# A change to a kernel

A Trainium2 kernel in raw Bass. Each change is traced through the code before it is run; then its result is given, and at the end why.

## The inputs

From the reference program:

~~~python
kernel_name = 'mk_prb_d1_jaxref_r8_9cd6d6'
~~~

The reference program's inputs, by name, type and shape:

~~~text
L0_attn_x: float32 [32, 256, 128]
L0_attn_W_x: float32 [256, 128]
L0_attn_b_x: float32 [256]
L0_attn_W_g: float32 [256, 128]
L0_attn_b_g: float32 [256]
L0_attn_conv_w: float32 [256, 1, 3]
L0_attn_conv_b: float32 [256]
L0_attn_A_raw: float32 [256, 16]
L0_attn_B_ssm: float32 [256, 16]
L0_attn_C_ssm: float32 [256, 16]
L0_attn_W_dt: float32 [256, 128]
L0_attn_b_dt: float32 [256]
L0_attn_W_out: float32 [128, 256]
L0_attn_b_out: float32 [128]
L0_attn_ln_g: float32 [128]
L0_attn_ln_b: float32 [128]
L0_ffn_W1: float32 [8, 128, 512]
L0_ffn_b1: float32 [8, 512]
L0_ffn_W2: float32 [8, 512, 128]
L0_ffn_b2: float32 [8, 128]
~~~

## The kernel

This version passes the check below. Parts that the changes do not touch are left out, as marked.

~~~python
from contextlib import ExitStack
import concourse.bass as bass
from concourse import mybir
ALU = mybir.AluOpType
ACT = mybir.ActivationFunctionType
AX_X = mybir.AxisListType.X
F32 = mybir.dt.float32
F32R = mybir.dt.float32r
BF16 = mybir.dt.bfloat16
I32 = mybir.dt.int32
U32 = mybir.dt.uint32
P = 128
Q = 32
NQ = P // Q
FT = 256
EPS = 1e-5
SOFT = 20.0
DT_MIN, DT_MAX = 0.001, 2.0
ROUND = 12582912.0
def ssm_moe_layer(nc, x, W_x, b_x, W_g, b_g, conv_w, conv_b, A_raw, B_ssm, C_ssm, W_dt, b_dt,
                  W_out, b_out, ln_g, ln_b, W1, b1, W2, b2, out):
    B, L, D = x.shape
    H, S = A_raw.shape
    E, _, DFF = W1.shape
    assert D == P and H % P == 0 and DFF % P == 0 and L % P == 0
    NTOK = B * L
    NT = NTOK // P
    HB = H // P
    KB = DFF // P
    NC = L // Q
    BC = B * NC
    CH = 512
    NCH = NTOK // CH
    TPC = CH // P
    NG = P // NQ
    NPAIR = HB * NG // 2
    PPB = NG // 2
    MAXT = (NTOK + E * (FT - 1)) // FT
    ROWS = (MAXT + 4) * FT
    PIECES = [0, NT // 8, NT // 2, NT]
    QT = len(PIECES) - 1
    NACT = [6, 12, 23]
    XT8 = NT // 8
    GB = 4
    NGATE = B // GB
    FH = FT // P
    CUT = [0, 4, 6, 8, 10, 12, 14, 16]
    NF = len(CUT) - 1
    NYP = 8
    NLOW = 3
    with ExitStack() as ctx:
        def sb(name, shape, dt=F32):
            return ctx.enter_context(nc.sbuf_tensor(name, shape, dt))
        def sem(name):
            return ctx.enter_context(nc.semaphore(name))
        xs_dram = nc.dram_tensor("sorted_tokens", [ROWS, D], F32).ap()
        ys_dram = nc.dram_tensor("sorted_outputs", [ROWS, D], F32).ap()
        xn_dram = nc.dram_tensor("normalised_tokens", [NTOK, D], F32).ap()
        RA = sb("RA", [P, NTOK])
        RB = sb("RB", [P, HB, NTOK])
        RC = sb("RC", [P, HB, NTOK])
        XN = RA[:, :].rearrange("p (t d) -> p t d", d=D)
        UT = [RA[:, :].rearrange("p (g c) -> p g c", g=NG), RC[:, 0, :].rearrange("p (g c) -> p g c", g=NG)]
        YT = [RC[:, 1, :], RA[:, :]]
        INTRA = RB[:, 0, 0:NTOK // 2].rearrange("p (g m) -> p g m", m=2 * Q)
        NGRP = HB * NG
        INJ = RB[:, 1, 0:NGRP * NQ * S].rearrange("p (g m) -> p g m", m=NQ * S)
        READ = RB[:, 1, NGRP * NQ * S:NGRP * NQ * S + NPAIR * P].rearrange("p (r m) -> p r m", m=P)
        RR = sb("RR", [P, 7 * CH], F32R)
        NSLOT = 4
# ... lines 71 to 73 left out
        needr = sb("needr", [1, MAXT + 4], I32)
        xh = [RR[:, s * CH:(s + 1) * CH] for s in range(2)]
        xl = [RR[:, (2 + s) * CH:(3 + s) * CH] for s in range(2)]
        PW = RR[:, 4 * CH:4 * CH + 2 * 3 * HB * P].rearrange("p (v j m) -> p v j m", v=2, m=P)
        W1h = [RR[:, o * DFF:(o + 1) * DFF] for o in (0, 1, 4)]
        W1l = [RR[:, o * DFF:(o + 1) * DFF] for o in (2, 3, 5)]
        XT = sb("XT", [P, 2 * FT], F32R)
        XTX = sb("XTX", [P, 4 * FT])
        XTF, XSIN = XTX[:, 0:2 * FT], XTX[:, 2 * FT:4 * FT]
        NTT = MAXT + 3
        TEXP = 25
        assert TEXP < NTOK // FT
        AR = sb("AR", [P, 11 * CH])
        ZERO = AR[:, 0:2 * CH]
        mb = [AR[:, (2 + s) * CH:(3 + s) * CH] for s in range(2)]
        eb = [AR[:, (4 + s) * CH:(5 + s) * CH] for s in range(2)]
        junk = AR[:, 6 * CH:7 * CH]
        W2S = [AR[:, s * DFF:(s + 1) * DFF].rearrange("p (k d) -> p k d", k=KB) for s in range(3)]
        RAWX = sb("RAWX", [P, DFF])
        W1RAW = [AR[:, 3 * CH:4 * CH], AR[:, 9 * CH:10 * CH], AR[:, 10 * CH:11 * CH], RAWX[:, :]]
        def raw_slot(k):
            return k + 1 if k < 2 else 0 if k % 2 == 0 else 3
        def raw_loads(k):
            return sum(raw_slot(j) == raw_slot(k) for j in range(k + 1))
        HID = [AR[:, (4 + 2 * n) * CH:(6 + 2 * n) * CH].rearrange("p (k t) -> p k t", k=KB) for n in range(2)]
        YSB = AR[:, 8 * CH:9 * CH]
        TG = AR[:, 9 * CH:11 * CH]
        identity = sb("identity", [P, P])
        vrows = sb("vrows", [8 + E * KB, P])
        VC = sb("VC", [P, 8 + E * KB])
# ... lines 104 to 125 left out
        acc1 = sb("acc1", [P, HB, NCH])
        acc2 = sb("acc2", [P, HB, NCH])
        sumx = sb("sumx", [P, NCH])
        sumt = sb("sumt", [P, 1])
        dtv = sb("dtv", [P, HB, 2])
        mean = sb("mean", [P, NT])
        rstd = sb("rstd", [P, NT])
# ... lines 133 to 136 left out
        epst, softc, c15, rnd = (consts[:, n:n + 1] for n in range(4))
        cmask = sb("cmask", [P, B * NC], BF16)
        A32 = sb("A32", [P, NPAIR])
        AP2 = sb("AP2", [P, 2, NPAIR])
        half4 = sb("half4", [P, 2, NQ])
        half = sb("half", [P, 2])
        jv = sb("jv", [P, Q + 1])
        jr = sb("jr", [P, Q])
        VG = (1, 3, 11, 12, 13, 15)
        def scaled(g):
            by_v = sum(v <= g for v in VG)
            return g + 1 - by_v, by_v
        wmean = sb("wmean", [P, HB + 1])
        fs = [[sb(f"fs{n}_{k}", [P, 16]) for n in range(5)] for k in range(3)]
        o = [0]
        def carve(region, n, dt=F32):
            a = region[:, o[0]:o[0] + n]
            o[0] += n
            return a if dt == F32 else a.bitcast(dt)
        RC1 = RC[:, 1, :]
        WRAW = carve(RC1, (3 * HB + HB) * D).rearrange("p (j d) -> p j d", d=D)
        WT = carve(RC1, 3 * HB * P)
        WOP = carve(RC1, HB * P).rearrange("p (b h) -> p b h", b=HB)
        ST = carve(RC1, NT * 6).rearrange("p (t k) -> p t k", k=6)
# ... lines 161 to 163 left out
        OH = carve(RC1, E * NT // 2, BF16)
        PI = carve(RC1, E * NT)
        PA = carve(RC1, E * NT)
        ONE = carve(RC1, E * NT)
        NUL = carve(RC1, P // 2, BF16)
        ONEB = carve(RC1, P // 2, BF16)
# ... lines 170 to 175 left out
        EX = carve(RC1, NS2).rearrange("p (b s j) -> p b s j", b=HB, s=S)
        ER = carve(RC1, HB * S * Q).rearrange("p (b s j) -> p b s j", b=HB, s=S)
        KP = carve(RC1, HB * (2 * Q - 1)).rearrange("p (b j) -> p b j", b=HB)
        TA = carve(RC1, HB * (Q + 1) * Q)
        TB = carve(RC1, HB * (Q + 1) * Q)
        D0 = [AR[:, 0:2 * BC], RAWX[:, :]]
        SX = [AR[:, 2 * (n + 1) * BC:2 * (n + 2) * BC] for n in range(2)]
        NDUO = NPAIR // 2
        DPB = PPB // 2
        TB8 = 8
        NB8 = NT // TB8
        TC = TB8 * D
        def batch(region, k):
            return region[:, k * TC:(k + 1) * TC].rearrange("p (t d) -> p t d", d=D)
        NAR = NB8 // 2
        GA = [batch(AR[:, 3 * CH:], n) for n in range(NAR)] + [batch(RB[:, 0, NTOK // 2:], n) for n in range(NB8 - NAR)]
        TH = NTOK // 4
        VV = [batch(RB[:, 1, o4:], k) for o4 in (0, 2 * TH, TH, 3 * TH) for k in range(2)]
        assert NB8 == 8 and NG * P == NTOK // 2 and NG * NQ * S == NTOK // 4 and PPB * P == NTOK // 4
        PS = ctx.enter_context(nc.psum_tensor("PS", [P, 8, 512], F32))
        ps = [PS[:, n, :] for n in range(8)]
        XB = [batch(RC[:, 1, :], NB8 - NAR + n) for n in range(NAR - 1)] + [batch(XTX[:, :], 0)] + [batch(RB[:, 0, :], n) for n in range(NB8 - NAR)]
        def vpsum(t):
            return ps[(t // 4) % 8][:, (t % 4) * D:(t % 4 + 1) * D]
        def vv(t):
            return VV[t // TB8][:, t % TB8, :]
# ... lines 202 to 232 left out
        s_fily = sem("sorted_outputs_cleared")
# ... lines 234 to 258 left out
        s_asp = sem("a_softplus_input")
        s_asq = sem("a_softplus_done")
        s_earg = sem("exponents_ready")
        s_eexp = sem("decays_ready")
        s_jv = sem("iotas_ready")
        s_mat = sem("matrices_ready")
        s_w1 = [sem(f"w1_loaded_{s}") for s in range(4)]
        s_w2 = [sem(f"w2_loaded_{s}") for s in range(3)]
        s_ws = sem("w1_split")
        s_b2 = sem("b2_pair_ready")
        s_xs = sem("sorted_tile_loaded")
        s_tt = sem("sorted_tile_transposed")
        s_xtr = sem("sorted_tile_in_place")
# ... lines 272 to 299 left out
        ZR = 2 * CH // D
        XSR = ROWS // P
        NZ = -(-XSR // ZR)
        YR = (ROWS - NTOK) // P
        NY = -(-YR // ZR)
# ... lines 305 to 314 left out
        NSMALL = len(small)
        def slot(i):
            return bass.ds((i & 1) * FT, FT)
        def tile_of(region, i):
            return region[:, slot(i)].rearrange("p (h d) -> p h d", h=FH)
        def gate_cols(n):
            return slice(n * GB * L, (n + 1) * GB * L)
        def expert_bounds(eng):
            eng.wait_ge(s_bnd, 1)
            return [0, *nc.values_load_multi_w_load_instructions(tsi[0:1, :], engines=(eng.engine,), min_val=1, max_val=MAXT)[1]]
        block = ctx.enter_context(nc.Block())
        @block.sync
        def _(sp):
# ... lines 328 to 333 left out
            for n in range(NZ):
                w = min(ZR, XSR - n * ZR) * D
                sp.dma_start(xs_z[:, n * ZR * D:n * ZR * D + w], ZERO[:, 0:w]).then_inc(s_fill, 16)
            for n in range(NY):
                w = min(ZR, YR - n * ZR) * D
                sp.dma_start(ys_dram[NTOK:ROWS, :].rearrange("(p r) d -> p (r d)", p=P)[:, n * ZR * D:n * ZR * D + w],
                             ZERO[:, 0:w]).then_inc(s_fily, 16)
            for k in range(2):
                sp.dma_start(W1RAW[raw_slot(k)], W1[k]).then_inc(s_w1[raw_slot(k)], 16)
            sp.wait_ge(s_nrm, QT)
            sp.wait_ge(s_nra, QT)
            def store_xn(c):
                if c >= 2:
                    sp.wait_ge(s_xt[c % 2], c // 2)
                sp.dma_start(xn_v[:, c * TPC:(c + 1) * TPC, :], XN[:, c * TPC:(c + 1) * TPC, :]).then_inc(s_xnd, 16)
            def load_w1(k):
                sp.dma_start(W1RAW[raw_slot(k)], W1[k % E]).then_inc(s_w1[raw_slot(k)], 16)
            def load_w2(k):
                sp.dma_start(W2S[k % 3], W2[k % E].rearrange("(k p) d -> p k d", p=P)).then_inc(s_w2[k % 3], 16)
                sp.dma_start(b2s[:, k % 3, :], b2[k % E:k % E + 1, :].broadcast_to([P, D])).then_inc(s_w2[k % 3], 16)
            for c in range(6):
                store_xn(c)
# ... lines 356 to 361 left out
            def wait_rows(i):
                sp.wait_ge(s_ready, sp.value_load(needr[0:1, i], min_val=1, max_val=NT))
            def load_tile(t):
                for q in range(NQ):
                    part = xs_v[q][t] if isinstance(t, int) else xs_v[q][bass.ds(t, 1)].rearrange("o b k a -> b (o k) a")
                    sp.dma_start(XSIN[Q * q:Q * q + Q, slot(t)].rearrange("p (k a) -> p k a", a=Q), part).then_inc(s_xs, 16)
            wait_rows(slice(0, 1))
            load_tile(0)
            sp.wait_ge(s_fill, 16 * NZ)
            sp.wait_ge(s_fily, 16 * NY)
            for s in range(2):
                load_w2(s)
            wait_rows(slice(1, 2))
            sp.wait_ge(s_xs, 16 * NQ)
            load_tile(1)
            for c in range(12, NCH):
                store_xn(c)
            sp.wait_ge(s_tt, 1)
            wait_rows(slice(2, 3))
            sp.wait_ge(s_xs, 2 * 16 * NQ)
            load_tile(2)
            for hb in range(HB):
# ... lines 384 to 388 left out
            sp.wait_ge(s_tt, 2)
            wait_rows(slice(3, 4))
            sp.wait_ge(s_xs, 3 * 16 * NQ)
            load_tile(3)
            for g in range(E):
# ... lines 394 to 402 left out
                with sp.Fori(bounds[g], bounds[g + 1]) as i:
                    sp.wait_ge(s_xs, i * (16 * NQ) + 4 * 16 * NQ)
                    sp.sem_inc(s_step2, 1)
                    sp.wait_ge(s_tt, i + 3)
                    sp.sem_inc(s_step2, 1)
                    wait_rows(bass.ds(i + 4, 1))
                    sp.sem_inc(s_step2, 1)
                    load_tile(i + 4)
# ... lines 411 to 413 left out
                    sp.sem_inc(s_step2, 1)
                    sp.dma_start(ys_v[bass.ds(i, 1)].rearrange("o p h d -> p (o h) d"), tile_of(YSB, i)).then_inc(s_yst, 16)
            def load_x(n):
                sp.dma_start(XB[n], x_v[:, n * TB8:(n + 1) * TB8, :]).then_inc(s_xg[n], 16)
            def load_xn(n):
                sp.dma_start(VV[n], xn_v[:, n * TB8:(n + 1) * TB8, :]).then_inc(s_xr[n], 16)
            sp.wait_ge(s_xs, bounds[E] * (16 * NQ) + 4 * 16 * NQ)
            sp.sem_inc(s_step2, 1)
            sp.wait_ge(s_tt, bounds[E] + 3)
# ... lines 423 to 451 left out
        def _(pool):
            nc.gpsimd.memset(ZERO, 0.0).then_inc(s_zero, 1)
            nc.gpsimd.iota(jv[:, :], [[1, Q + 1]], base=0, channel_multiplier=0,
                           allow_small_or_imprecise_dtypes=True).then_inc(s_jv, 1)
            nc.gpsimd.iota(jr[:, :], [[-1, Q]], base=Q - 1, channel_multiplier=0,
                           allow_small_or_imprecise_dtypes=True).then_inc(s_jv, 1)
            nc.gpsimd.memset(identity[:, :], 0.0).then_inc(s_const, 1)
            nc.gpsimd.memset(NUL, 0.0).then_inc(s_const, 1)
            nc.gpsimd.memset(cmask[:, :], 1.0).then_inc(s_const, 1)
# ... lines 461 to 488 left out
            def prepare(g):
                pool.wait_ge(s_w2[g % 3], 32 * (g // 3 + 1))
                pool.wait_ge(s_w2[(g + 1) % 3], 32 * ((g + 1) // 3 + 1))
                if g >= 1:
                    pool.wait_ge(s_yad, bounds[g])
                nc.gpsimd.tensor_tensor(b2p[:, :], b2s[:, g % 3, :], b2s[:, (g + 1) % 3, :], ALU.add).then_inc(s_b2, 1)
                pool.wait_ge(s_b2, 3 * g + 1)
                nc.gpsimd.tensor_scalar(b2p[:, :], b2p[:, :], 0.5, 0.0, ALU.mult, ALU.add).then_inc(s_b2, 1)
                pool.wait_ge(s_b2, 3 * g + 2)
                pool.wait_ge(s_small, 16 * NSMALL)
                nc.gpsimd.tensor_tensor(b2p[:, :], b2p[:, :], lnb[:, :], ALU.add).then_inc(s_b2, 1)
                pool.wait_ge(s_b2, 3 * g + 3)
# ... lines 501 to 516 left out
            def low_part(i):
                pool.wait_ge(s_xtr, i + 1)
                nc.gpsimd.tensor_tensor(XT[:, FT:2 * FT], XTF[:, slot(i)], XT[:, 0:FT].bitcast(F32), ALU.subtract
                                        ).then_inc(s_xlo, 1)
# ... lines 521 to 555 left out
        def _(act):
# ... lines 557 to 562 left out
            def quarter(q):
                act.wait_ge(s_lnv, q + 1)
                c = slice(PIECES[q], PIECES[q + 1])
                nc.scalar.activation(lt[5][:, c], lt[1][:, c], ACT.Ln, bias=epst).then_inc(s_act, 1)
                act.wait_ge(s_act, q + 1)
                nc.scalar.activation(rstd[:, c], lt[5][:, c], ACT.Exp, scale=-0.5).then_inc(s_lny, 1)
            def high(s, i):
                act.wait_ge(s_xt[s], i + 1)
                if not isinstance(i, int) or i:
                    act.wait_ge(s_pr[2][HB - 1], i * 2 + (s - 1))
                nc.scalar.activation(xh[s], ps[s], ACT.Copy, accum_out=sumx[:, bass.ds(i * 2 + s, 1)]).then_inc(s_hi[s], 1)
            def normalise(q):
                act.wait_ge(s_nmr, q + 1)
                for t in range(PIECES[q + 1] - NACT[q], PIECES[q + 1]):
                    if t == NT - 12:
                        high(0, 0)
                        high(1, 0)
                    ins = nc.scalar.activation(XN[:, t, :], XN[:, t, :], ACT.Identity, scale=rstd[:, t:t + 1],
                                               bias=nmr[:, t:t + 1])
                ins.then_inc(s_nra, 1)
            def weights():
                act.wait_ge(s_wt, 4 * HB)
                PWH = PW[:, 0, :, :].rearrange("p j m -> p (j m)")
                for b, n in ((0, 4 * P), (1, 2 * P)):
                    w = slice(b * 4 * P, b * 4 * P + n)
                    nc.scalar.activation(WT[:, w], ps[b][:, 0:n], ACT.Copy).then_inc(s_wr, 1)
                    nc.scalar.activation(PWH[:, w], ps[b][:, 0:n], ACT.Copy).then_inc(s_wh, 1)
                nc.scalar.activation(WoT[:, :, :].rearrange("p b d -> p (b d)"), ps[3][:, 2 * P:4 * P], ACT.Copy).then_inc(s_wo, 1)
# ... lines 591 to 598 left out
            def gate_input(c):
                for hb in range(HB):
                    act.wait_ge(s_pr[2][hb], c + 1)
                    nc.scalar.activation(RC[:, hb, bass.ds(c * CH, CH)], ps[6 + hb], ACT.Identity,
                                         bias=bg[:, hb:hb + 1]).then_inc(s_ge[hb], 1)
            def softplus(c, blocks=range(HB)):
                for hb in blocks:
                    act.wait_ge(s_min[hb], c + 1)
                    nc.scalar.activation(eb[hb], mb[hb], ACT.Exp).then_inc(s_exp[hb], 1)
                    act.wait_ge(s_exp[hb], c + 1)
                    nc.scalar.activation(eb[hb], eb[hb], ACT.Ln, bias=1.0, accum_out=acc1[:, hb, bass.ds(c, 1)]
                                         ).then_inc(s_ln[hb], 1)
# ... lines 611 to 630 left out
            def high_weights(k):
                act.wait_ge(s_w1[raw_slot(k)], 16)
                nc.scalar.activation(W1h[k], W1RAW[raw_slot(k)], ACT.Copy).then_inc(s_wsh, 1)
            high_weights(0)
            act.wait_ge(s_tt, 1)
            nc.scalar.activation(XT[:, 0:FT], XTF[:, 0:FT], ACT.Copy).then_inc(s_xtr, 1)
            softplus(NCH - 1)
            act.wait_ge(s_pr[2][HB - 1], NCH)
            high_weights(1)
            gate_input(NCH - 1)
            NPIECE = HB * NGATE
            RCF = RC[:, :, :].rearrange("p b t -> p (b t)")
            def gate_piece(n):
                z = RCF[:, bass.ds(n * (GB * L), GB * L)]
                nc.scalar.activation(z, z, ACT.Tanh, scale=0.5).then_inc(s_sig, 1)
            def place_tile(i):
                act.wait_ge(s_tt, i + 1)
                act.wait_ge(s_xlo, i)
                nc.scalar.activation(XT[:, 0:FT], XTF[:, slot(i)], ACT.Copy).then_inc(s_xtr, 1)
            def hidden(g, i):
                for n in range(2):
                    e = (g + n) % E
                    for k in range(KB):
                        if k % 2 == 0:
                            act.wait_ge(s_m1[n], i * KB + (k + 2))
                        nc.scalar.activation(HID[n][:, k, :], ps[2 * n + k // 2][:, (k % 2) * FT:(k % 2 + 1) * FT],
                                             ACT.Relu, bias=B1C[:, e, k:k + 1]).then_inc(s_re[n], 1)
            def output(i):
                act.wait_ge(s_m2, i + 1)
                act.wait_ge(s_yst, i * 16 + 16)
                for h in range(FH):
                    ins = nc.scalar.activation(YSB[:, bass.ds((i & 1) * FT + h * D, D)], ps[5 + h][:, 0:D], ACT.Copy, scale=0.5)
                ins.then_inc(s_ysb, 1)
# ... lines 664 to 672 left out
            def expert_tile(g, i):
                hidden(g, i)
                place_tile(i + 1)
                if g < 2:
                    with act.If(i < NPIECE):
                        gate_piece(nc.s_assert_within(i, 0, NPIECE - 1, skip_runtime_bounds_check_because="the If"))
                with act.If(i == TEXP):
                    act.wait_ge(s_earg, 1)
                    nc.scalar.activation(EX, EX, ACT.Exp).then_inc(s_eexp, 1)
                    nc.scalar.activation(ER, ER, ACT.Exp).then_inc(s_eexp, 1)
                output(i)
            for g in range(E):
                if g == 2:
                    with act.If(bounds[2] < NPIECE):
                        with act.Fori(bounds[2], NPIECE) as n:
                            gate_piece(n)
                if 1 <= g < E - 1:
# ... lines 690 to 693 left out
                if g == 0:
                    with act.If(bounds[1] > 1):
                        with act.Fori(1, bounds[1]) as i:
                            expert_tile(0, i)
                else:
                    with act.Fori(bounds[g], bounds[g + 1]) as i:
                        expert_tile(g, i)
            def decay(q):
                if q >= 2:
                    act.wait_ge(s_scan, q - 1)
                for k in range(2):
                    r = 2 * q + k
                    nc.scalar.activation(D0[q % 2][:, k * BC:(k + 1) * BC], cmask[:, :], ACT.Identity,
                                         scale=A32[:, r:r + 1]).then_inc(s_d0, 1)
# ... lines 708 to 718 left out
            def scale_groups(k):
                act.wait_ge(s_fr, k + 1)
                for g in range(CUT[k], CUT[k + 1]):
                    if g in VG:
                        continue
                    for t in range(4 * g, 4 * g + 4):
                        j = t - 4 * CUT[k]
                        ins = nc.scalar.activation(vv(t), vpsum(t), ACT.Copy, scale=fs[k % 3][3][:, j:j + 1])
                    ins.then_inc(s_fn, 1)
# ... lines 728 to 745 left out
        def _(dve):
            count = [0]
            def link(ins):
                count[0] += 1
                ins.then_inc(s_dve, 1)
                dve.wait_ge(s_dve, count[0])
            V = nc.vector
# ... lines 753 to 763 left out
            def refine(v, y, a, b_):
                link(V.tensor_tensor(a, y, y, ALU.mult))
                link(V.tensor_tensor(b_, a, v, ALU.mult))
                link(V.tensor_scalar(a, b_, -0.5, 1.5, ALU.mult, ALU.add))
                link(V.tensor_tensor(y, y, a, ALU.mult))
            def variance(st, m, v, t1, t2):
                V.tensor_tensor(m, st[:, :, 1], st[:, :, 4], ALU.add)
                V.tensor_tensor(t1, st[:, :, 1], st[:, :, 4], ALU.subtract)
                link(V.tensor_tensor(v, st[:, :, 2], st[:, :, 5], ALU.add))
                link(V.scalar_tensor_tensor(t2, t1, 0.25, t1, ALU.mult, ALU.mult))
                V.tensor_scalar(m, m, 0.5, None, ALU.mult)
                link(V.scalar_tensor_tensor(t1, v, 1.0 / D, t2, ALU.mult, ALU.add))
# ... lines 776 to 792 left out
            def scales(q):
                c = slice(PIECES[q], PIECES[q + 1])
                link(V.tensor_tensor(xd[:, c, :], XN[:, c, 0:2], mean[:, c].rearrange("p (t o) -> p t o", o=1).broadcast_to(
                    [P, PIECES[q + 1] - PIECES[q], 2]), ALU.subtract))
                dve.wait_ge(s_lny, q + 1)
                y, a, b_ = rstd[:, c], lt[7][:, c], lt[8][:, c]
                link(V.tensor_tensor(a, y, y, ALU.mult))
                link(V.scalar_tensor_tensor(b_, lt[1][:, c], EPS, a, ALU.add, ALU.mult))
                link(V.tensor_scalar(a, b_, -0.5, 1.5, ALU.mult, ALU.add))
                link(V.tensor_tensor(y, y, a, ALU.mult))
                V.scalar_tensor_tensor(nmr[:, c], mean[:, c], -1.0, rstd[:, c], ALU.mult, ALU.mult).then_inc(s_nmr, 1)
# ... lines 804 to 823 left out
            def low(s, i):
                dve.wait_ge(s_hi[s], i + 1)
                V.tensor_tensor(xl[s], ps[s], xh[s].bitcast(F32), ALU.subtract).then_inc(s_lo[s], 1)
# ... lines 827 to 847 left out
            def clamp(c, hb):
                dve.wait_ge(s_pr[0][hb], c + 1)
                if not isinstance(c, int) or c:
                    dve.wait_ge(s_exp[hb], c)
                V.scalar_tensor_tensor(mb[hb], ps[2 + hb], bdt[:, hb:hb + 1], softc.broadcast_to([P, CH]), ALU.add, ALU.min,
                                       accum_out=acc2[:, hb, bass.ds(c, 1)]).then_inc(s_min[hb], 1)
            def split_low(k):
                dve.wait_ge(s_wsh, k + 1)
                V.tensor_tensor(W1l[k % 3], W1RAW[raw_slot(k)], W1h[k % 3].bitcast(F32), ALU.subtract).then_inc(s_ws, 1)
            def low_tile(i):
                dve.wait_ge(s_xtr, i + 1)
                V.tensor_tensor(XT[:, FT:2 * FT], XTF[:, slot(i)], XT[:, 0:FT].bitcast(F32), ALU.subtract
                                ).then_inc(s_xlo, 1)
            done = [0]
            def tiles_to(n):
                for i in range(done[0], min(n, NTT)):
                    dve.wait_ge(s_xs, 16 * NQ * (i + 1))
                    if i >= 2:
                        dve.wait_ge(s_xlo, i - 1)
                        dve.wait_ge(s_tt, i - 1)
                    V.transpose(XTF[:, slot(i)].rearrange("p (k b) -> p k b", b=Q),
                                XSIN[:, slot(i)].rearrange("p (k a) -> p k a", a=Q)).then_inc(s_tt, 1)
                    done[0] = i + 1
            def step(s, i, last=False):
# ... lines 872 to 875 left out
                if last:
                    dve.wait_ge(s_hi[0], NCH // 2)
                    dve.wait_ge(s_hi[1], NCH // 2)
                    V.tensor_reduce(sumt[:, :], sumx[:, :], AX_X, ALU.add).then_inc(s_sumx, 1)
                    split_low(0)
                    low_tile(0)
# ... lines 882 to 911 left out
            for i in range(1, NCH // 2 - 1):
                step(0, i)
                step(1, i)
            tiles_to(2)
            step(0, NCH // 2 - 1)
            step(1, NCH // 2 - 1, last=True)
            split_low(1)
            tiles_to(3)
            for hb in range(HB):
                dve.wait_ge(s_ue[hb], NCH)
            dve.wait_ge(s_ws, 2)
            def ahead(j):
                return (10 * j + 67) // 21
            def split_weights(k):
                dve.wait_ge(s_w1[raw_slot(k)], 16 * raw_loads(k))
                V.tensor_copy(W1h[k % 3], W1RAW[raw_slot(k)]).then_inc(s_wsh, 1)
                split_low(k)
            for hb in range(HB):
                for n in range(NGATE):
                    c = gate_cols(n)
                    u, z = RB[:, hb, c], RC[:, hb, c]
                    u3 = u.rearrange("p (b l) -> p b l", l=L)
                    t3 = TG.rearrange("p (b l) -> p b l", l=L)
# ... lines 935 to 950 left out
                    link(V.tensor_tensor(z, u, TG, ALU.add))
                    tiles_to(ahead(third + 2) if third else 5)
                    if hb == 0 and n == 0:
                        dve.wait_ge(s_ready, NT)
# ... lines 955 to 958 left out
                    link(V.transpose(UT[hb][:, :, n * w:(n + 1) * w].rearrange("p g c -> p c g"),
                                     z.rearrange("p (c i) -> p c i", i=Q)))
                    tiles_to(ahead(third + 3))
            for hb in range(HB):
                dve.wait_ge(s_min[hb], NCH)
                dve.wait_ge(s_ln[hb], NCH)
            dve.wait_ge(s_sumr, 1)
            V.tensor_reduce(dtv[:, :, 0], acc1[:, :, :], AX_X, ALU.add)
            link(V.tensor_reduce(dtv[:, :, 1], acc2[:, :, :], AX_X, ALU.add))
            link(V.tensor_tensor(dtv[:, :, 1], bdtm[:, :], dtv[:, :, 1], ALU.subtract))
            link(V.tensor_tensor(dtv[:, :, 0], dtv[:, :, 0], dtv[:, :, 1], ALU.add))
            link(V.tensor_scalar(dtv[:, :, 0], dtv[:, :, 0], 1.0 / NTOK, DT_MIN, ALU.mult, ALU.max))
            link(V.tensor_scalar(dtv[:, :, 0], dtv[:, :, 0], DT_MAX, None, ALU.min))
            dve.wait_ge(s_asq, 2)
            link(V.tensor_tensor(Aneg[:, :, :], sv[:, :, :], sv2[:, :, :], ALU.add))
            link(V.tensor_scalar(Aneg[:, :, :], Aneg[:, :, :], -1.0, None, ALU.mult))
            for hb in range(HB):
                link(V.tensor_scalar(aval[:, hb, :], Aneg[:, hb, :], dtv[:, hb, 0:1], None, ALU.mult))
            dve.wait_ge(s_jv, 2)
            av = aval[:, :, :].rearrange("p b (s o) -> p b s o", o=1)
            for hb in range(HB):
                V.tensor_tensor(EX[:, hb], av[:, hb].broadcast_to([P, S, Q + 1]),
                                jv[:, :].rearrange("p (o j) -> p o j", o=1).broadcast_to([P, S, Q + 1]), ALU.mult)
                ins = V.tensor_tensor(ER[:, hb], av[:, hb].broadcast_to([P, S, Q]),
                                      jr[:, :].rearrange("p (o j) -> p o j", o=1).broadcast_to([P, S, Q]), ALU.mult)
            ins.then_inc(s_earg, 1)
            tiles_to(27)
            for n in range(3 * NTOK // 2 // CH):
                hb, c = (0, n * CH) if n < NCH // 2 else (1, n * CH - NTOK // 2)
                V.memset(RB[:, hb, c:c + CH], 0.0)
                if n in (11, 23):
                    tiles_to(28 + n // 12)
            V.memset(KP.rearrange("p b j -> p (b j)"), 0.0)
            dve.wait_ge(s_const, 6)
            dve.wait_ge(s_wo, 1)
            V.tensor_reduce(wmean[:, 0:HB], WoT[:, :, :], AX_X, ALU.add)
            link(V.tensor_reduce(wmean[:, HB:HB + 1], bo[:, :], AX_X, ALU.add))
            for b in range(HB):
                V.scalar_tensor_tensor(WoT[:, b, :], wmean[:, b:b + 1].broadcast_to([P, D]), -1.0 / D, WoT[:, b, :],
                                       ALU.mult, ALU.add)
            link(V.scalar_tensor_tensor(bo[:, :], wmean[:, HB:HB + 1].broadcast_to([P, D]), -1.0 / D, bo[:, :],
                                        ALU.mult, ALU.add))
            link(V.tensor_copy(bop[:, :], bo[:, :]))
            link(V.tensor_tensor(bor[:, :], bo[:, :], bop[:, :], ALU.subtract))
            V.tensor_copy(bop[Q:2 * Q, :], bor[Q:2 * Q, :])
            link(V.tensor_copy(bop[2 * Q:, :], bor[2 * Q:, :]))
            link(V.tensor_tensor(bor[2 * Q:, :], bor[2 * Q:, :], bop[2 * Q:, :], ALU.subtract))
            link(V.tensor_copy(bop[2 * Q:, :], bor[2 * Q:, :]))
            link(V.tensor_reduce(half4[:, :, :], identity[:, :].rearrange("p (q h s) -> p h q s", q=NQ, h=2), AX_X, ALU.add))
            link(V.tensor_reduce(half[:, :], half4[:, :, :], AX_X, ALU.add))
            tiles_to(30)
            dve.wait_ge(s_eexp, 1)
            V.tensor_scalar(sv[:, :, :], EX[:, :, :, 1], -1.0, None, ALU.add)
            link(V.tensor_scalar(sv2[:, :, :], Aneg[:, :, :], 1e-6, None, ALU.add))
            link(V.reciprocal(sv2[:, :, :], sv2[:, :, :]))
            link(V.tensor_tensor(sv[:, :, :], sv[:, :, :], sv2[:, :, :], ALU.mult))
            link(V.tensor_tensor(sv[:, :, :], sv[:, :, :], Bssm[:, :, :], ALU.mult))
            link(V.tensor_tensor(sv2[:, :, :], sv[:, :, :], Cssm[:, :, :], ALU.mult))
            KT = TA[:, 0:HB * Q * S].rearrange("p (b j s) -> p b j s", b=HB, s=S)
            for hb in range(HB):
                ins = V.tensor_tensor(KT[:, hb], EX[:, hb, :, 0:Q].rearrange("p s j -> p j s"),
                                      sv2[:, hb, :].rearrange("p (o s) -> p o s", o=1).broadcast_to([P, Q, S]), ALU.mult)
            link(ins)
            for hb in range(HB):
                ins = V.tensor_reduce(KP[:, hb, Q - 1:2 * Q - 1], KT[:, hb], AX_X, ALU.add)
            link(ins)
            TO = TA[:, 0:HB * Q * Q].rearrange("p (b i j) -> p b i j", b=HB, j=Q)
            TT = TB[:, 0:HB * Q * Q].rearrange("p (b g i) -> p b g i", b=HB, i=Q)
            tiles_to(31)
            for j in range(Q):
                ins = V.tensor_copy(TO[:, :, :, j], KP[:, :, Q - 1 - j:2 * Q - 1 - j])
            link(ins)
            tiles_to(32)
            link(V.transpose(TB[:, 0:HB * Q * Q].rearrange("p (b g i) -> p b i g", b=HB, i=Q), TO))
            IN5 = INTRA.rearrange("p (b g) (w i) -> p b g w i", b=HB, i=Q)
            for q in range(NQ):
                r = slice(Q * q, Q * q + Q)
                for hb in range(HB):
                    ins = V.tensor_copy(IN5[r, hb, :, q % 2, :], TT[r, hb])
                if q % 2:
                    tiles_to(32 + q // 2)
            link(ins)
            IE = TA[:, 0:HB * S * Q].rearrange("p (b s j) -> p b s j", b=HB, s=S)
            IT = TB[:, 0:HB * S * Q].rearrange("p (b g s) -> p b g s", b=HB, s=S)
            dve.wait_ge(s_eexp, 2)
            for hb in range(HB):
                ins = V.tensor_tensor(IE[:, hb], ER[:, hb],
                                      sv[:, hb, :].rearrange("p (s o) -> p s o", o=1).broadcast_to([P, S, Q]), ALU.mult)
            link(ins)
            link(V.transpose(TB[:, 0:HB * S * Q].rearrange("p (b g s) -> p b s g", b=HB, s=S), IE))
            INJ5 = INJ.rearrange("p (b g) (q s) -> p b g q s", b=HB, q=NQ)
            for q in range(NQ):
                r = slice(Q * q, Q * q + Q)
                for hb in range(HB):
                    ins = V.tensor_copy(INJ5[r, hb, :, q, :], IT[r, hb])
            link(ins)
            tiles_to(34)
            RD = TA.rearrange("p (b i x) -> p b i x", b=HB, x=Q)
            for hb in range(HB):
                for rep in range(Q // S):
                    V.tensor_tensor(RD[:, hb, 0:Q, rep * S:(rep + 1) * S],
                                    EX[:, hb, :, 1:Q + 1].rearrange("p s j -> p j s"),
                                    Cssm[:, hb, :].rearrange("p (o s) -> p o s", o=1).broadcast_to([P, Q, S]), ALU.mult)
                    ins = V.tensor_copy(RD[:, hb, Q, rep * S:(rep + 1) * S], EX[:, hb, :, Q])
            link(ins)
            tiles_to(35)
            for hb in range(HB):
                ins = V.transpose(TB.rearrange("p (b g i) -> p b i g", b=HB, i=Q + 1)[:, hb],
                                  RD[:, hb])
            link(ins)
            RT = TB.rearrange("p (r a i) -> p a r i", a=2, i=Q + 1)
            for ab in range(2):
                for q in range(NQ):
                    src = slice(Q * q, Q * (q + 1))
                    dst = slice(Q * (2 * (q // 2) + ab), Q * (2 * (q // 2) + ab + 1))
                    m = Q * (2 * ab + q % 2)
                    V.tensor_scalar(READ[dst, :, m:m + Q], RT[src, ab, :, 0:Q], half[src, q % 2:q % 2 + 1], None, ALU.mult)
                    ins = V.tensor_scalar(AP2[dst, q % 2, :], RT[src, ab, :, Q], half[src, q % 2:q % 2 + 1], None, ALU.mult)
                if ab == 0:
                    tiles_to(36)
            link(ins)
            link(V.tensor_tensor(A32[:, :], AP2[:, 0, :], AP2[:, 1, :], ALU.add))
            bounds = expert_bounds(dve)
            tiles_to(MAXT)
            dve.wait_ge(s_re[0], bounds[E] * KB)
            for n in range(2):
# ... lines 1085 to 1087 left out
            def y_piece(hb, n):
                if n == 0:
                    dve.wait_ge(s_yev, (hb + 1) * PPB)
                if hb == 0 and NB8 - NAR <= n < NB8 - 1:
                    dve.wait_ge(s_xb, n - (NB8 - NAR) + 1)
                w = BC // NYP
                V.transpose(YT[hb][:, n * w * Q:(n + 1) * w * Q].rearrange("p (c i) -> p c i", i=Q),
                            UT[hb][:, :, n * w:(n + 1) * w].rearrange("p g c -> p c g")).then_inc(s_ytr, 1)
            def add_x(n):
                dve.wait_ge(s_gat[n], 16 * TB8)
                dve.wait_ge(s_xg[n], 16)
                V.tensor_tensor(GA[n], GA[n], XB[n], ALU.add).then_inc(s_xb, 1)
            XQ = (DPB - 3, DPB + 1, DPB + 4)
# ... lines 1101 to 1116 left out
            def scale_batch(k):
                w = 4 * (CUT[k + 1] - CUT[k])
                sq, a, _, y, b_ = (f[:, 0:w] for f in fs[k % 3])
                dve.wait_ge(s_fy, k + 1)
                link(V.tensor_tensor(a, y, y, ALU.mult))
                link(V.scalar_tensor_tensor(b_, sq, EPS * D, a, ALU.add, ALU.mult))
                link(V.scalar_tensor_tensor(a, b_, -0.5 / D, c15.broadcast_to([P, w]), ALU.mult, ALU.add))
                V.tensor_tensor(y, y, a, ALU.mult).then_inc(s_fr, 1)
            def scale_gain(g):
                k = max(j for j in range(NF) if CUT[j] <= g)
                dve.wait_ge(s_fr, k + 1)
                for t in range(4 * g, 4 * g + 4):
                    j = t - 4 * CUT[k]
                    ins = V.scalar_tensor_tensor(vv(t), vpsum(t), fs[k % 3][3][:, j:j + 1], lng[:, :], ALU.mult, ALU.mult)
                ins.then_inc(s_fp, 1)
            def by_scalar(n):
                return [g for g in (2 * n, 2 * n + 1) if g not in VG]
            def gain(n):
                w = 4 * len(by_scalar(n))
                dve.wait_ge(s_fn, scaled(by_scalar(n)[-1])[0])
                part = VV[n][:, 0:w, :]
                V.tensor_tensor(part, part, lng[:, :].rearrange("p (o d) -> p o d", o=1).broadcast_to([P, w, D]), ALU.mult
                                ).then_inc(s_fg, 1)
            def add_base(n):
                dve.wait_ge(s_fg, sum(len(by_scalar(m)) > 0 for m in range(n + 1)))
                dve.wait_ge(s_fp, scaled(2 * n + 1)[1])
                dve.wait_ge(s_xb, n + 1)
                V.tensor_tensor(VV[n], VV[n], GA[n], ALU.add).then_inc(s_fo, 1)
# ... lines 1145 to 1192 left out
        def _(pe):
            T = nc.tensor
            pe.wait_ge(s_const, 6)
            pe.wait_ge(s_wraw, 64)
            for n in range(4 * HB):
# ... lines 1198 to 1200 left out
                src = WRAW[:, n, :] if n < 3 * HB else WOP[:, n - 3 * HB, :]
                T.transpose(ps[bank][:, (n % 4) * P:(n % 4 + 1) * P], src, identity[:, :]).then_inc(s_wt, 1)
            pe.wait_ge(s_small, 16 * NSMALL)
            R = 8 + E * KB
            T.transpose(ps[2][:, 0:R], vrows[:, :], identity[0:R, 0:R]).then_inc(s_vt, 1)
            def transpose_chunk(s, i):
                t0 = (i * 2 + s) * TPC
                q = sum(t0 >= b for b in PIECES[1:])
                pe.wait_ge(s_nrm, q + 1)
                pe.wait_ge(s_nra, q + 1)
                if i:
                    pe.wait_ge(s_lo[s], i)
                for t in range(TPC):
                    ins = T.transpose(ps[s][:, t * P:(t + 1) * P], XN[:, t0 + t, :], identity[:, :])
                ins.then_inc(s_xt[s], 1)
# ... lines 1216 to 1221 left out
            def project(s, i, parts=range(3)):
                c = i * 2 + s
                pe.wait_ge(s_lo[s], i + 1)
                for j in parts:
                    free = (s_min, s_ue, s_ge)[j]
                    for hb in range(HB):
                        if not isinstance(c, int) or c:
                            pe.wait_ge(free[hb], c)
                        n, bank = j * HB + hb, ps[2 + 2 * j + hb]
                        T.matmul(bank, PW[:, 0, n, :], xh[s], start=True, stop=False)
                        T.matmul(bank, PW[:, 0, n, :], xl[s], start=False, stop=False)
                        T.matmul(bank, PW[:, 1, n, :], xh[s], start=False, stop=True).then_inc(s_pr[j][hb], 1)
# ... lines 1234 to 1260 left out
            for g in range(E):
# ... lines 1262 to 1265 left out
                with pe.Fori(bounds[g], bounds[g + 1]) as i:
                    pe.wait_ge(s_xlo, i + 1)
                    for n in range(2):
# ... lines 1269 to 1273 left out
                        for k in range(KB):
# ... lines 1275 to 1277 left out
                            T.matmul(bank, W1h[slot][:, w], XT[:, FT:2 * FT], start=False, stop=False)
                            T.matmul(bank, W1l[slot][:, w], XT[:, 0:FT], start=False, stop=True).then_inc(s_m1[n], 1)
                    if g == 0:
                        pe.wait_ge(s_ue[1], NCH)
# ... lines 1282 to 1308 left out
            def out_bank(r, w):
                return ps[2 + 2 * (r % 3) + w][:, 0:BC]
# ... lines 1311 to 1336 left out
            def first_half(n):
                pe.wait_ge(s_ytr, n * NYP // (NT // 4) + 1)
                pe.wait_ge(s_xr[n // 2], 16)
                if n >= 8:
                    pe.wait_ge(s_fn, scaled(n - 8)[0])
                    pe.wait_ge(s_fp, scaled(n - 8)[1])
                T.matmul(ps[n % 8].rearrange("p (t d) -> p t d", d=D), first[:, :],
                         bop[:, :].rearrange("p (o d) -> p o d", o=1).broadcast_to([P, 4, D]), start=True, stop=False)
                T.matmul(ps[n % 8], identity[:, :], VV[n // 2][:, 4 * (n % 2):4 * (n % 2) + 4, :].rearrange("p t d -> p (t d)"),
                         start=False, stop=False)
                for t in range(4 * n, 4 * n + 4):
                    T.matmul(vpsum(t), YT[0][:, t * P:(t + 1) * P], WoT[:, 0, :], start=False, stop=False)
            def second_half(n):
                pe.wait_ge(s_ytr, NYP + n * NYP // (NT // 4) + 1)
                for t in range(4 * n, 4 * n + 4):
                    ins = T.matmul(vpsum(t), YT[1][:, t * P:(t + 1) * P], WoT[:, 1, :], start=False, stop=(t % 4 == 3))
                ins.then_inc(s_po, 1)
# ... lines 1354 to 1360 left out
_INS = ['x', 'W_x', 'b_x', 'W_g', 'b_g', 'conv_w', 'conv_b', 'A_raw', 'B_ssm', 'C_ssm', 'W_dt', 'b_dt', 'W_out', 'b_out',
        'ln_g', 'ln_b']
_INS = ['L0_attn_' + n for n in _INS] + ['L0_ffn_' + n for n in ('W1', 'b1', 'W2', 'b2')]
_OUTS = [((32, 256, 128), 'float32')]
def kernel(**inputs):
# ... lines 1366 to 1371 left out
    for name in _INS:
        a = _np.ascontiguousarray(inputs[name])
        arrays[f"in_{name}_dram"] = a
        args.append(nc.dram_tensor(f"in_{name}_dram", a.shape, _mybir.dt.from_np(a.dtype), kind="ExternalInput").ap())
    for i, (shape, dtype) in enumerate(_OUTS):
        dt = _mybir.dt.from_np(_np.dtype(dtype))
        args.append(nc.dram_tensor(f"out_{i}_dram", shape, dt, kind="ExternalOutput").ap())
# ... lines 1379 to 1383 left out
~~~

## The check

Each version is built for the chip and then run in the instruction-level simulator with its race detector on. The run must end, and the outputs must be finite and agree with the reference within bounds. A version can fail by a data race, a semaphore race, a deadlock, NaN or inf, wrong values, a read of memory that it has not written, or a refusal by the build. The simulator fills memory that was never written with NaN and refuses most reads of bytes that still belong to an earlier tile.

## Change 1, to the kernel above

~~~diff
--- before.py
+++ after.py
@@ -55,6 +55,7 @@
             return ctx.enter_context(nc.semaphore(name))
         xs_dram = nc.dram_tensor("sorted_tokens", [ROWS, D], F32).ap()
         ys_dram = nc.dram_tensor("sorted_outputs", [ROWS, D], F32).ap()
+        zero_dram = nc.dram_tensor("zero_row", [1, NTOK // 2], F32).ap()
         xn_dram = nc.dram_tensor("normalised_tokens", [NTOK, D], F32).ap()
         RA = sb("RA", [P, NTOK])
         RB = sb("RB", [P, HB, NTOK])
@@ -81,8 +82,9 @@
         XTX = sb("XTX", [P, 4 * FT])
         XTF, XSIN = XTX[:, 0:2 * FT], XTX[:, 2 * FT:4 * FT]
         NTT = MAXT + 3
-        TEXP = 25
-        assert TEXP < NTOK // FT
+        TEXP = 26
+        TZERO = 27
+        assert TEXP < TZERO < NTOK // FT
         AR = sb("AR", [P, 11 * CH])
         ZERO = AR[:, 0:2 * CH]
         mb = [AR[:, (2 + s) * CH:(3 + s) * CH] for s in range(2)]
@@ -140,6 +142,8 @@
         AP2 = sb("AP2", [P, 2, NPAIR])
         half4 = sb("half4", [P, 2, NQ])
         half = sb("half", [P, 2])
+        quad = sb("quad", [P, NQ])
+        odd = sb("odd", [P, 2])
         jv = sb("jv", [P, Q + 1])
         jr = sb("jr", [P, Q])
         VG = (1, 3, 11, 12, 13, 15)
@@ -262,6 +266,9 @@
         s_eexp = sem("decays_ready")
         s_jv = sem("iotas_ready")
         s_mat = sem("matrices_ready")
+        s_zrow = sem("zero_row_stored")
+        s_gdone = sem("gates_done")
+        s_rzero = sem("reading_matrix_cleared")
         s_w1 = [sem(f"w1_loaded_{s}") for s in range(4)]
         s_w2 = [sem(f"w2_loaded_{s}") for s in range(3)]
         s_ws = sem("w1_split")
@@ -338,6 +345,7 @@
                 w = min(ZR, YR - n * ZR) * D
                 sp.dma_start(ys_dram[NTOK:ROWS, :].rearrange("(p r) d -> p (r d)", p=P)[:, n * ZR * D:n * ZR * D + w],
                              ZERO[:, 0:w]).then_inc(s_fily, 16)
+            sp.dma_start(zero_dram.rearrange("o (r c) -> (o r) c", c=2 * CH), ZERO[0:NTOK // (4 * CH), :]).then_inc(s_zrow, 16)
             for k in range(2):
                 sp.dma_start(W1RAW[raw_slot(k)], W1[k]).then_inc(s_w1[raw_slot(k)], 16)
             sp.wait_ge(s_nrm, QT)
@@ -369,6 +377,7 @@
             load_tile(0)
             sp.wait_ge(s_fill, 16 * NZ)
             sp.wait_ge(s_fily, 16 * NY)
+            sp.wait_ge(s_zrow, 16)
             for s in range(2):
                 load_w2(s)
             wait_rows(slice(1, 2))
@@ -680,6 +689,10 @@
                     act.wait_ge(s_earg, 1)
                     nc.scalar.activation(EX, EX, ACT.Exp).then_inc(s_eexp, 1)
                     nc.scalar.activation(ER, ER, ACT.Exp).then_inc(s_eexp, 1)
+                with act.If(i == TZERO):
+                    act.wait_ge(s_gdone, 1)
+                    act.wait_ge(s_zrow, 16)
+                    act.dma_start(RB[:, 1, NTOK // 2:NTOK], zero_dram.broadcast_to([P, NTOK // 2])).then_inc(s_rzero, 16)
                 output(i)
             for g in range(E):
                 if g == 2:
@@ -921,7 +934,7 @@
                 dve.wait_ge(s_ue[hb], NCH)
             dve.wait_ge(s_ws, 2)
             def ahead(j):
-                return (10 * j + 67) // 21
+                return (10 * j + 64) // 20
             def split_weights(k):
                 dve.wait_ge(s_w1[raw_slot(k)], 16 * raw_loads(k))
                 V.tensor_copy(W1h[k % 3], W1RAW[raw_slot(k)]).then_inc(s_wsh, 1)
@@ -963,7 +976,7 @@
                 dve.wait_ge(s_min[hb], NCH)
                 dve.wait_ge(s_ln[hb], NCH)
             dve.wait_ge(s_sumr, 1)
-            V.tensor_reduce(dtv[:, :, 0], acc1[:, :, :], AX_X, ALU.add)
+            V.tensor_reduce(dtv[:, :, 0], acc1[:, :, :], AX_X, ALU.add).then_inc(s_gdone, 1)
             link(V.tensor_reduce(dtv[:, :, 1], acc2[:, :, :], AX_X, ALU.add))
             link(V.tensor_tensor(dtv[:, :, 1], bdtm[:, :], dtv[:, :, 1], ALU.subtract))
             link(V.tensor_tensor(dtv[:, :, 0], dtv[:, :, 0], dtv[:, :, 1], ALU.add))
@@ -982,12 +995,7 @@
                 ins = V.tensor_tensor(ER[:, hb], av[:, hb].broadcast_to([P, S, Q]),
                                       jr[:, :].rearrange("p (o j) -> p o j", o=1).broadcast_to([P, S, Q]), ALU.mult)
             ins.then_inc(s_earg, 1)
-            tiles_to(27)
-            for n in range(3 * NTOK // 2 // CH):
-                hb, c = (0, n * CH) if n < NCH // 2 else (1, n * CH - NTOK // 2)
-                V.memset(RB[:, hb, c:c + CH], 0.0)
-                if n in (11, 23):
-                    tiles_to(28 + n // 12)
+            tiles_to(28)
             V.memset(KP.rearrange("p b j -> p (b j)"), 0.0)
             dve.wait_ge(s_const, 6)
             dve.wait_ge(s_wo, 1)
@@ -1006,7 +1014,9 @@
             link(V.tensor_copy(bop[2 * Q:, :], bor[2 * Q:, :]))
             link(V.tensor_reduce(half4[:, :, :], identity[:, :].rearrange("p (q h s) -> p h q s", q=NQ, h=2), AX_X, ALU.add))
             link(V.tensor_reduce(half[:, :], half4[:, :, :], AX_X, ALU.add))
-            tiles_to(30)
+            link(V.tensor_reduce(quad[:, :], identity[:, :].rearrange("p (q i) -> p q i", q=NQ), AX_X, ALU.add))
+            link(V.tensor_tensor(odd[:, :], quad[:, 0:2], quad[:, 2:4], ALU.add))
+            tiles_to(29)
             dve.wait_ge(s_eexp, 1)
             V.tensor_scalar(sv[:, :, :], EX[:, :, :, 1], -1.0, None, ALU.add)
             link(V.tensor_scalar(sv2[:, :, :], Aneg[:, :, :], 1e-6, None, ALU.add))
@@ -1024,20 +1034,15 @@
             link(ins)
             TO = TA[:, 0:HB * Q * Q].rearrange("p (b i j) -> p b i j", b=HB, j=Q)
             TT = TB[:, 0:HB * Q * Q].rearrange("p (b g i) -> p b g i", b=HB, i=Q)
+            tiles_to(30)
+            lag0 = KP[:, :, Q - 1:Q]
+            link(V.tensor_copy(TO, bass.AP(lag0.tensor, lag0.offset, [lag0.ap[0], lag0.ap[1], (1, Q), (-1, Q)])))
+            link(V.transpose(TB[:, 0:HB * Q * Q].rearrange("p (b g i) -> p b i g", b=HB, i=Q), TO))
             tiles_to(31)
-            for j in range(Q):
-                ins = V.tensor_copy(TO[:, :, :, j], KP[:, :, Q - 1 - j:2 * Q - 1 - j])
-            link(ins)
-            tiles_to(32)
-            link(V.transpose(TB[:, 0:HB * Q * Q].rearrange("p (b g i) -> p b i g", b=HB, i=Q), TO))
             IN5 = INTRA.rearrange("p (b g) (w i) -> p b g w i", b=HB, i=Q)
-            for q in range(NQ):
-                r = slice(Q * q, Q * q + Q)
+            for w in range(2):
                 for hb in range(HB):
-                    ins = V.tensor_copy(IN5[r, hb, :, q % 2, :], TT[r, hb])
-                if q % 2:
-                    tiles_to(32 + q // 2)
-            link(ins)
+                    V.tensor_scalar(IN5[:, hb, :, w, :], TT[:, hb], odd[:, w:w + 1], None, ALU.mult)
             IE = TA[:, 0:HB * S * Q].rearrange("p (b s j) -> p b s j", b=HB, s=S)
             IT = TB[:, 0:HB * S * Q].rearrange("p (b g s) -> p b g s", b=HB, s=S)
             dve.wait_ge(s_eexp, 2)
@@ -1045,14 +1050,15 @@
                 ins = V.tensor_tensor(IE[:, hb], ER[:, hb],
                                       sv[:, hb, :].rearrange("p (s o) -> p s o", o=1).broadcast_to([P, S, Q]), ALU.mult)
             link(ins)
-            link(V.transpose(TB[:, 0:HB * S * Q].rearrange("p (b g s) -> p b s g", b=HB, s=S), IE))
+            tiles_to(32)
+            link(V.transpose(IT.rearrange("p b g s -> p b s g"), IE))
             INJ5 = INJ.rearrange("p (b g) (q s) -> p b g q s", b=HB, q=NQ)
             for q in range(NQ):
-                r = slice(Q * q, Q * q + Q)
                 for hb in range(HB):
-                    ins = V.tensor_copy(INJ5[r, hb, :, q, :], IT[r, hb])
+                    ins = V.tensor_scalar(INJ5[:, hb, :, q, :], IT[:, hb], quad[:, q:q + 1], None, ALU.mult)
+                if q == 1:
+                    tiles_to(33)
             link(ins)
-            tiles_to(34)
             RD = TA.rearrange("p (b i x) -> p b i x", b=HB, x=Q)
             for hb in range(HB):
                 for rep in range(Q // S):
@@ -1061,11 +1067,13 @@
                                     Cssm[:, hb, :].rearrange("p (o s) -> p o s", o=1).broadcast_to([P, Q, S]), ALU.mult)
                     ins = V.tensor_copy(RD[:, hb, Q, rep * S:(rep + 1) * S], EX[:, hb, :, Q])
             link(ins)
-            tiles_to(35)
+            tiles_to(34)
             for hb in range(HB):
                 ins = V.transpose(TB.rearrange("p (b g i) -> p b i g", b=HB, i=Q + 1)[:, hb],
                                   RD[:, hb])
             link(ins)
+            tiles_to(35)
+            dve.wait_ge(s_rzero, 16)
             RT = TB.rearrange("p (r a i) -> p a r i", a=2, i=Q + 1)
             for ab in range(2):
                 for q in range(NQ):
~~~

### Trace

1. The hunks, in order.
 - DRAM tensor `zero_dram` [1, 4096].
 - `TEXP` 25 to 26, new `TZERO` 27.
 - New SBUF `quad` [P,4] and `odd` [P,2].
 - Semaphores `s_zrow`, `s_gdone`, `s_rzero`.
 - SP stores `ZERO` rows into `zero_dram`, and waits on it before `load_w2`.
 - ACT at tile 27 issues a DMA into `RB[:, 1, NTOK // 2:NTOK]`.
 - `ahead` becomes `(10 * j + 64) // 20`.
 - `s_gdone` is attached to the `acc1` reduce.
 - 24 memsets of `RB` are removed, and the `tiles_to` calls are shifted.
 - `quad` and `odd` are computed.
 - `TO` is filled by one copy through a hand-built pattern.
 - `INTRA` and `INJ` are built by masked `tensor_scalar`; the `link` after `INTRA` is gone.
 - DVE waits for `s_rzero` before writing `READ`.

2. Sizes. The output shape and the asserts give B=32, L=256, D=128, NTOK=8192, NT=64, NG=32, BC=256, NCH=16. `NG * NQ * S == NTOK // 4` gives S=16, and `PPB * P == NTOK // 4` gives PPB=16; `L0_attn_A_raw` [256, 16] gives HB=2, so NPAIR=32, NGRP=64. INTRA is `RB[:,0,0:4096]`, INJ `RB[:,1,0:4096]`, READ `RB[:,1,4096:8192]`. The removed memsets covered hb 0 columns 0..4095 for n=0..7, and hb 1 columns 0..8191 for n=8..23. Those are exactly these three areas, so each needs a replacement for its zeros.

3. Does INTRA still get all its bytes? `IN5[:, hb, :, w, :]` for w in 0,1 and hb in 0,1 is 4 x 32 x 32 = 4096 columns on all 128 partitions: complete. `quad[p,q]` sums `identity[p, 32q..32q+31]`, which is 1 exactly when p lies in quadrant q. `odd[:, 0]` = quad0+quad2 and `odd[:, 1]` = quad1+quad3. The old code put quadrant q at `q % 2`, so the masks match. The masked value `TT` comes from a transpose of a full `TO`, which is finite, so 0 times it is 0.

4. INJ: q=0..3, hb=0,1, each [P,32,16], gives 4 x 2 x 512 = 4096 columns. The mask `quad[:, q:q + 1]` reproduces `r = slice(Q * q, ...)`. The `identity` behind `quad` is read after `dve.wait_ge(s_const, 6)`, and both new ops are linked before use as pointer scalars. This matters because the Trainium skill's VectorE page says a statistic just written is read stale as the next op's scalar; the links close that.

5. READ: DVE writes only chosen 32 x 32 blocks, so the rest must come zero from the DMA. The DMA covers 4096..8191, the whole of READ. `dve.wait_ge(s_rzero, 16)` stands before the first `READ[dst, ...]` write, so the DMA cannot overwrite the blocks. The source store is `ZERO[0:4, :]`, [4,1024], against `(o r) c` with c=1024, which is [4,1024] = 4096 elements. Every byte of `zero_dram` is written, and `act.wait_ge(s_zrow, 16)` orders the read after it.

6. Is `ZERO` overwritten before the new store reads it? `W2S[0]` and `W2S[1]` cover AR 0..1023. The only `load_w2` calls before the wait would be a fault, but `sp.wait_ge(s_zrow, 16)` precedes `for s in range(2): load_w2(s)`. `mb[0]` starts at column 1024. The `s_zero` wait for the memset is in left-out lines, but the store follows other reads of `ZERO` in the same stream.

7. Can the ACT DMA hit RB while a gate op still reads it? `s_gdone` rides on the `acc1` reduce, after the last gate piece's `link(V.tensor_tensor(z, u, TG, ALU.add))` and linked transpose. Between that reduce and the old memsets no printed line touches RB. The earlier RB writes were already ordered before the DVE reads by `dve.wait_ge(s_ue[hb], NCH)`. The DMA's columns 4096.. are disjoint from INJ, which DVE may be writing at the same time. `s_gdone` gets one increment and one waited value.

8. Run-time count. `expert_tile` is emitted for every g, but `i == TZERO` is met once: total tiles are at least 8192/256 = 32 > 27, and tile 27 belongs to one expert range. `s_rzero` ends at 16. The g=0 loop starts at 1, which does not skip 27.

9. Deadlock around tile 26. ACT tile 26 does `place_tile(27)`, which needs `s_tt` ≥ 28: supplied by `tiles_to(28)`, which comes before DVE's `s_eexp` wait. `s_earg` is incremented just before it. DVE's `tiles_to(29)` does i=28, needing `s_xlo` ≥ 27, i.e. `place_tile(26)` in ACT tile 25: available. Its data is `load_tile(28)` in SP trip 24, needing `s_tt` ≥ 27. Then `s_eexp` ≥ 1 is met in ACT tile 26.

10. Tile 27. `place_tile(28)` needs `s_tt` ≥ 29, given by `tiles_to(29)` before the `s_eexp` wait. `s_gdone` is long raised. DVE `tiles_to(30)` needs `s_xlo` ≥ 28, `place_tile(27)` in tile 26, ahead of the exps. `tiles_to(31)` needs `place_tile(28)` in tile 27, ahead of the new If. `tiles_to(32)` needs `place_tile(29)` in tile 28; ACT does not wait for its own DMA, so it gets there. `tiles_to(35)` needs `s_xlo` ≥ 33, `place_tile(32)` in tile 31, which always exists. The `s_rzero` wait then finds the DMA issued. No cycle.

11. `ahead`. j=3: 97//21=4, new 94//20=4. j=20: 12, new 13. If the last j is 48: 26, new 27. The last asks for i=26, needing `s_xlo` ≥ 25, `place_tile(25)` in ACT tile 24, before `TEXP`. For an early piece m, ACT needs `s_tt` ≥ m+2 and the formula gives about 1.5m+3, so supply is ample. The weight splits between pieces are left out; a one-tile shift against expert ranges of several tiles is not shown to close a cycle.

12. The hand-built copy. Old: `TO[i,j]` = `KP[Q-1-j+i]`. New: offset at KP column 31, dims (63,2), (1,32), (-1,32), giving 31+i-j, range 0..62 of 63. It stays in its block, with dim 0 the row step. Source and destination are both [P,2,32,32]; three free dims are within the 4-D tensor layout. KP is memset whole and its reduce is linked, so no unwritten byte is read.

13. The missing `link` after INTRA: its ops read TB, and the next write to TB is the IE transpose. Between stands `link(ins)` on IE, a later DVE op; the skill calls the VectorE queue strict FIFO, so its wait covers the INTRA reads. IE writes TA, whose last reader was the linked transpose. INJ ends with `link(ins)` before TB is rewritten; with `tiles_to(33)` at q=1, `ins` still comes from q=3.

14. Space grows by 24 bytes per partition before padding. The printed buffers alone are 208,896 bytes up to RAWX, with many hidden ones, so the total cannot be formed; growth is tiny. The new semaphores are likewise only three. The DMA from ACT is HWDGE with a 128-partition outer dim and contiguous rows, far below 65,535 descriptors.

15. Weighing. No printed line leads to a fault. The riskiest new access is the ACT DMA into READ, closed on one side by `s_gdone` and on the other by `dve.wait_ge(s_rzero, 16)`. Residual risk lies in the negative-step pattern's acceptance and in the hidden weight-split lines. The forecast is that the version passes.

Verdict before the run: it passes the check (chance of passing: 83 in 100).

### Result

The version passed the check. It also gave the right result on a Trainium2 chip.

## Why change 1 passed

A near version failed with a data race:

~~~text
RaceCondition: Single-core race (core 0)
WRITE(AR) without proper synchronization with prior op READ(AR) that updates zero_row_stored to 16, but this WRITE only waited on zero_row_stored >= 0. Both are SDMA packets (numbered per (queue, engine) ring, over the whole run, in the order their producers registered them): prior is packets on HWDGE queue of SP (qSPDynamicHW) engines 0,1,2,3 (#34 on engine 0); current is packets on HWDGE queue of SP (qSPDynamicHW) engines 0,1,2,3,4,5,6,7,8,9,10,11,12,13,14,15 (#54 on engine 0): the two DMAs spray these bytes over their engines differently (or the simulator does not know which engine moves wh [cut]
[cut]
~~~

From that version to this one:

~~~diff
--- before.py
+++ after.py
@@ -83,6 +83,6 @@
         XTF, XSIN = XTX[:, 0:2 * FT], XTX[:, 2 * FT:4 * FT]
         NTT = MAXT + 3
-        TEXP = 28
-        TZERO = 29
+        TEXP = 26
+        TZERO = 27
         assert TEXP < TZERO < NTOK // FT
         AR = sb("AR", [P, 11 * CH])
@@ -378,4 +378,5 @@
             sp.wait_ge(s_fill, 16 * NZ)
             sp.wait_ge(s_fily, 16 * NY)
+            sp.wait_ge(s_zrow, 16)
             for s in range(2):
                 load_w2(s)
~~~

The delicate place is the new store out of `ZERO`, which is `AR[:, 0:2 * CH]`, columns 0 to 1023. `load_w2(0)` and `load_w2(1)` write `W2S[0]` and `W2S[1]` over those columns. `sp.wait_ge(s_zrow, 16)` before `for s in range(2): load_w2(s)` holds SP until the store has finished. The waits on `s_fill` and `s_fily` cover only the older fills, and ACT's own `s_zrow` wait does not hold SP.

The near version lacks that line. Its message names a WRITE(AR) that "only waited on zero_row_stored >= 0" after a READ(AR) that raises the semaphore to 16. The read is the store of four `ZERO` rows, on engines 0 to 3; the write is likely the first `load_w2`, on engines 0 to 15. The differing `TEXP` and `TZERO` concern ACT tiles, not this pair.

The deciding rule comes from the Trainium skill's DMA page: nothing orders DMAs across the 16 engines, and these two spread the bytes over their engines differently, so sharing a queue does not order the write after the read; the wait for the full semaphore count does.

The removed zero fills are replaced soundly. Masked writes cover all 4096 columns each of `INTRA` and `INJ`. The DMA clears `READ` between `s_gdone` and `dve.wait_ge(s_rzero, 16)`.

The trace in hindsight. The forecast was right. Step 6 decided it, naming the wait the near version lacks; steps 3 to 5 and 7 close the replacement of the memsets.

Step 11 is false at "needing `s_xlo` ≥ 25, `place_tile(25)` in ACT tile 24": a count of 25 needs `place_tile(24)`, in ACT tile 23, so the slack is one tile larger. Step 14's "The printed buffers alone are 208,896 bytes up to RAWX" omits `needr`, at least 144 bytes more since `MAXT` is at least 32.

Step 6 left the `s_zero` wait and step 11 the weight splits to left-out lines. The pass settles, for this run, those doubts, the space total and the build's acceptance of the negative-step pattern.

To carry over. When a change adds a DMA that reads a buffer later reused, check that the reuse is ordered after those reads: for instance by a wait on that DMA's own semaphore at its full count, in the reusing engine or in one whose later signal it waits for, or by the rings where the reuse is a DMA whose writes follow those reads in the same rings; waits on older DMAs from the same queue do not cover it.
